# A change to a kernel

A Trainium2 kernel in raw Bass. Each change is traced through the code before it is run; then its result is given, and at the end why.

## The inputs

From the reference program:

~~~python
kernel_name = 'mk_seq_postln_d2_jaxref_r8_1ad02a'
~~~

The reference program's inputs, by name, type and shape:

~~~text
L0_attn_x: float32 [4, 512, 256]
L0_attn_Wq: float32 [256, 256]
L0_attn_Wk: float32 [256, 256]
L0_attn_Wv: float32 [256, 256]
L0_attn_Wo: float32 [256, 256]
L0_attn_Wb: float32 [256, 16]
L0_ffn_amp_w: float32 [256, 256]
L0_ffn_amp_b: float32 [256]
L0_ffn_ph_w: float32 [256, 256]
L0_ffn_ph_b: float32 [256]
L0_ffn_ent_w: float32 [2, 256, 1024]
L0_ffn_ent_b: float32 [2, 1024]
L0_ffn_ent_pw: float32 [2, 1024, 256]
L0_ffn_ent_pb: float32 [2, 256]
L0_ffn_path_w: float32 [2, 2, 256, 256]
L0_ffn_path_b: float32 [2, 2, 256]
L0_ffn_phase: float32 [2, 2, 256]
L0_ffn_ln3_g: float32 [2, 256]
L0_ffn_ln3_b: float32 [2, 256]
L0_ffn_ln4_g: float32 [2, 256]
L0_ffn_ln4_b: float32 [2, 256]
L1_attn_c_attn_w: float32 [288, 256]
L1_attn_c_attn_b: float32 [288]
L1_attn_c_proj_w: float32 [256, 256]
L1_attn_c_proj_b: float32 [256]
L1_ffn_Wg: float32 [256, 8]
L1_ffn_W: float32 [8, 256, 256]
L1_ffn_b: float32 [8, 256]
~~~

## The kernel

This version passes the check below. Parts that the changes do not touch are left out, as marked.

~~~python
import itertools
from contextlib import ExitStack
import numpy as np
import concourse.bass as bass
from concourse import mybir
ALU = mybir.AluOpType
ACT = mybir.ActivationFunctionType
AX = mybir.AxisListType
F32 = mybir.dt.float32
BF16 = mybir.dt.bfloat16
I32 = mybir.dt.int32
P = 128
B, N, D, H = 4, 512, 256, 16
HD = D // H
# ... lines 15 to 22 left out
SCALE = HD ** -0.5
# ... lines 24 to 43 left out
def phase_qkv(nc, g):
    with ExitStack() as ctx:
# ... lines 46 to 64 left out
        ps = g.ps
# ... lines 66 to 93 left out
        def _(act):
# ... lines 95 to 114 left out
            def exp(q):
                be = g.beta[:, q * G4:(q + 1) * G4, :]
                act.wait_ge(v_sb, (q + 1) * G4)
                nc.scalar.activation(be, be, ACT.Exp, scale=-1.0).then_inc(bexp, 1)
# ... lines 119 to 290 left out
    ps = g.ps
# ... lines 292 to 309 left out
        tmp = sb("update", [P, 64 * H2])
# ... lines 311 to 493 left out
                c = s // 2
                for f in range(2):
                    if s:
                        pe.wait_ge(is_ok[f], s)
                    for q in range(2):
                        for j in range(4):
                            r = slice(SLOT * j, SLOT * j + SLOT)
                            last = nc.tensor.matmul(ps[:, 4 * f + j, WB * q:WB * (q + 1)], UW[r, 2 * f + q, c, :], IS[r, f, q, :, :].rearrange("p b e -> p (b e)"), start=True, stop=True)
                    last.then_inc(vn_ps[f], 1)
                if s + 1 < NB2:
                    for f in range(2):
                        pe.wait_ge(vn_ok[f], s + 1)
                        for q in range(2):
                            for j in range(4):
                                last = nc.tensor.matmul(ps[SLOT * j:SLOT * j + SLOT, 4 * f, 2 * WB + WB * q:2 * WB + WB * (q + 1)], g.KBP[:, c, 4 * (2 * f + q) + j, :],
                                                        VA[:, s % NV, f, j, q, :, :].rearrange("p b e -> p (b e)"), start=True, stop=True)
                        last.then_inc(su_ps[f], 1)
        @block.vector
        def _(dve):
            def state(s, f):
                dve.wait_ge(su_ps[f], s)
                if s > 1:
                    dve.wait_ge(is_ok[f], s - 1)
                st = IS[:, f, :, :, :].rearrange("p q b e -> p (q b e)")
                nc.vector.scalar_tensor_tensor(out=st, in0=ps[:, 4 * f, 2 * WB:4 * WB], scalar=eye[:, HD:HD + 1], in1=st, op0=ALU.mult, op1=ALU.add).then_inc(is_ok[f], 1)
            for s in range(NB2):
                for f in range(2):
                    if s:
                        state(s, f)
                for f in range(2):
                    dve.wait_ge(vn_ps[f], s + 1)
                    if s >= NV:
                        dve.wait_ge(vc_ok, B * ((s - NV) // 2 + 1))
                    nc.vector.tensor_tensor(VA[:, s % NV, f, :, :, :, :].rearrange("p j q b e -> p j q (b e)"), ps[:, 4 * f:4 * f + 4, 0:2 * WB].rearrange("p j (q n) -> p j q n", q=2),
                                            bcast(own[:, s % 2, :], [[0, 4], [0, 2], [1, WB]]), ALU.mult).then_inc(vn_ok[f], 1)
        @block.scalar
        def _(act):
            for i in range(2):
                heads_stored(act, g, i)
            act.wait_ge(ones_ok, 1)
            load_heads(act, g, 1)
        @block.gpsimd
        def _(pool):
            def chunk(c):
                for f in range(2):
                    pool.wait_ge(vn_ok[f], 2 * c + 2)
                if c >= 2:
                    pool.wait_ge(vc_out[c % 2], 16 * B * (c // 2))
                for b in range(B):
                    r = slice(R * b, R * b + R)
                    out = VC[r, c % 2, :, 0:HD].rearrange("p (f q j) e -> p f j q e", f=2, q=2)
                    for f in range(2):
                        v0, v1 = (VA[r, (2 * c + i) % NV, f, :, :, b, :] for i in range(2))
                        last = nc.gpsimd.tensor_tensor(out[:, f, :, :, :], v0, v1, ALU.add)
                        if f == 1:
                            last.then_inc(vc_ok, 1)
            nc.gpsimd.memset(g.KS[:, :, :, :], 1.0).then_inc(ones_ok, 1)
            for i in range(2):
                heads_stored(pool, g, i)
            pool.wait_ge(ones_ok, 1)
            for c in range(NT):
                chunk(c)
                if c in (6, 8):
                    x = c - 6
                    pool.dma_start(g.QS[:, 0, x:x + 2, :], g.heads_d[0].rearrange("p (x b n) -> p x b n", x=HG, b=B)[:, x:x + 2, 0, :]).then_inc(g.heads_ld[0], 16)
                if 10 <= c < 14:
                    load_keys(pool, g, 0, c - 10)
        @block.sync
        def _(sp):
            sp.dma_start(g.maskq[:, :], g.maskq_d).then_inc(mask_ld, 16)
            for c in range(NT):
                for b in range(B):
                    sp.wait_ge(vc_ok, B * c + b + 1)
                    sp.dma_start(g.VN[R * (c % 4):R * (c % 4) + R, b, c // 4, :], VC[R * b:R * b + R, c % 2, :, :].rearrange("p h e -> p (h e)")).then_inc(vc_out[c % 2], 16)
            for i in range(2):
                sp.wait_ge(vc_out[i], 16 * B * NT // 2)
            sp.wait_ge(mask_ld, 16)
KEYS = [[(0, 0)], [(1, 512), (3, 896)], [(2, 1024)]]
SPAN = [(0, 512), (512, 512), (1024, 256)]
ROWS = [[(3, 0)], [(1, 0)], [(1, 0)], [(3, 0)], [(2, 0), (0, 384)], [(2, 0), (0, 384)]]
# ... lines 574 to 583 stand in the diff
PV_NEEDS = [max(SCORE_POS[u] for u in range(UNITS) for kb, _ in KEYS[u // 2] if kb * P < q1) + 1 for _, q0, q1 in PV_TURNS]
def row_unit(n):
    return [(n // UNITS, ROW_SEQ[n % UNITS])] if n < UNITS * NGRP else []
SCORE_AT, ROW_AT = {}, {}
for _n in range(LEAD):
    for _i in range(2):
        ROW_AT[_n // UNITS, ROW_SEQ[_n % UNITS], _i] = len(ROW_AT)
    if _n == UNITS - 1:
        ROW_AT[0, UNITS, 0] = len(ROW_AT)
for _G in range(NGRP):
    for _k in range(UNITS):
        for _i in range(2):
            if _i == 0 or SCORE_ORDER[_k] not in ONE_BANK:
                SCORE_AT[_G, SCORE_ORDER[_k], _i] = len(SCORE_AT)
            for _H, _u in row_unit(LEAD + UNITS * _G + _k):
                ROW_AT[_H, _u, _i] = len(ROW_AT)
        if _k == MAXT_AT and _G + 1 < NGRP:
            ROW_AT[_G + 1, UNITS, 0] = len(ROW_AT)
        for _x, _t in enumerate(PV_TURNS):
            if _t[0] == _k and _G:
                SCORE_AT[_G - 1, UNITS, _x] = len(SCORE_AT)
for _x in range(len(PV_TURNS)):
    SCORE_AT[NGRP - 1, UNITS, _x] = len(SCORE_AT)
def load_heads(eng, g, b):
    eng.dma_start(g.QS[:, b % g.NS, :, :], g.heads_d[0].rearrange("p (x b n) -> p x b n", x=HG, b=B)[:, :, b, :]).then_inc(g.heads_ld[b], 16)
    for j in range(4):
        load_keys(eng, g, b, j)
def load_keys(eng, g, b, j):
    r = slice(SLOT * j + HD, SLOT * j + 2 * HD)
    eng.dma_start(g.KS[r, b % g.NS, :, :], g.heads_d[1, r].rearrange("p (x b n) -> p x b n", x=HG, b=B)[:, :, b, :]).then_inc(g.heads_ld[b], 16)
def phase_attention(nc, g, name, OT, QT, KT, streamed, max_row, va):
    with ExitStack() as ctx:
        sb = lambda n, s, d=F32: ctx.enter_context(nc.sbuf_tensor(f"{name}_{n}", s, d))
        sem = semaphores(nc, ctx, f"{name}_")
        ps = g.ps
        PT = sb("probs", [P, 2, 4, PTW])
        QM = sb("q_and_max", [P, 2, N])
        mx = sb("neg_max_rows", [P, 2, 4, P])
        junk = sb("masked_scores", [P, 4, N], BF16)
        zero_ok, row_ps, row_ok = sem("max_rows_zeroed"), sem("score_rows_psum"), sem("score_rows_read")
        e_ps, x_ok, p_ok, pv_ok = sem("scoresT_psum"), sem("score_bank_read"), sem("masked_probs"), sem("pv_done")
        block = ctx.enter_context(nc.Block())
        def e_bank(G, u, i):
            return SCORE_AT[G, u, 0 if u in ONE_BANK else i] % 4
        def row_bank(G, u, i):
            return 4 + ROW_AT[G, u, i] % 4
        @block.sync
        def _(sp):
            if streamed:
                for b in range(g.NS, B):
                    sp.wait_ge(e_ps, 2 * UNITS * HG * (b - g.NS + 1))
                    load_heads(sp, g, b)
                    if b == g.NS:
                        load_early_ffn_weights(sp, g)
        @block.tensor
        def _(pe):
            def scoresT(G, u, i, part):
                b, gq, j = G // HG, G % HG, 2 * (u % 2) + i
                if part == 0 and (G, u, i) in SCORE_AT:
                    if SCORE_AT[G, u, i] >= 4:
                        pe.wait_ge(x_ok, SCORE_AT[G, u, i] - 3)
                    if u == SCORE_ORDER[0] and i == 0:
                        pe.wait_ge(row_ok, ROW_AT[G, UNITS, 0] + 1)
                kb, o = KEYS[u // 2][part]
                o -= SPAN[u // 2][0] - (i * SPAN[u // 2][1] if u in ONE_BANK else 0)
                w = N - kb * P
                r = slice(SLOT * j, SLOT * j + SLOT)
                mm = nc.tensor.matmul(ps[:, e_bank(G, u, i), o:o + w], KT(b, gq)[r, kb * P:(kb + 1) * P], QM[r, G % 2, kb * P:N], start=True, stop=True)
                if part == len(KEYS[u // 2]) - 1:
                    mm.then_inc(e_ps, 1)
            def rows(G, u, i, part):
                b, gq, j = G // HG, G % HG, 2 * (u % 2) + i
                if part == 0:
                    if ROW_AT[G, u, i] >= 4:
                        pe.wait_ge(row_ok, ROW_AT[G, u, i] - 3)
                    if streamed and u == ROW_SEQ[0] and i == 0 and gq == 0:
                        pe.wait_ge(g.heads_ld[b], 16 * (5 if b else 6))
                t, o = ROWS[u][part]
                w = (t + 1) * P
                r = slice(SLOT * j, SLOT * j + SLOT)
                mm = nc.tensor.matmul(ps[:, row_bank(G, u, i), o:o + w], QT(b, gq)[r, t * P:(t + 1) * P], KT(b, gq)[r, 0:w], start=True, stop=True)
                if part == len(ROWS[u]) - 1:
                    mm.then_inc(row_ps, 1)
            def maxT(G):
                pe.wait_ge(row_ok, max(ROW_AT[G, UNITS, 0] - 3, ROW_AT[G, ROW_SEQ[-1], 1] + 1))
                for t in range(4):
                    last = nc.tensor.transpose(ps[:, row_bank(G, UNITS, 0), t * P:(t + 1) * P], mx[:, G % 2, t, :], g.idf[:, :])
                last.then_inc(row_ps, 1)
            def pv(G, x):
                b, gq = G // HG, G % HG
                _, q0, q1 = PV_TURNS[x]
                pe.wait_ge(p_ok, 2 * UNITS * G + 2 * PV_NEEDS[x])
                pe.wait_ge(x_ok, SCORE_AT[G, UNITS, x] - 3)
                blocks = [kb for kb in range(4) if kb * P < q1]
                for kb in blocks:
                    lo = max(q0, kb * P)
                    o = PT_AT[kb] - kb * P
                    for j in range(4):
                        last = nc.tensor.matmul(ps[SLOT * j:SLOT * j + SLOT, e_bank(G, UNITS, x), lo:q1], va(b, kb, 4 * gq + j), PT[:, G % 2, j, o + lo:o + q1],
                                                start=(kb == 0), stop=(kb == blocks[-1]))
                last.then_inc(pv_ok, 1)
            def step(S, row):
                for part in range(2):
                    for i in range(2):
                        for G, u in S:
                            if part < len(KEYS[u // 2]):
                                scoresT(G, u, i, part)
                        for G, u in row:
                            if part < len(ROWS[u]):
                                rows(G, u, i, part)
            pe.wait_ge(zero_ok, 1)
            for n in range(LEAD):
                step([], row_unit(n))
                if n == UNITS - 1:
                    maxT(0)
            for G in range(NGRP):
                for k in range(UNITS):
                    step([(G, SCORE_ORDER[k])], row_unit(LEAD + UNITS * G + k))
                    if k == MAXT_AT and G + 1 < NGRP:
                        maxT(G + 1)
                    for x, turn in enumerate(PV_TURNS):
                        if turn[0] == k and G:
                            pv(G - 1, x)
            for x in range(len(PV_TURNS)):
                pv(NGRP - 1, x)
        @block.vector
        def _(dve):
            nc.vector.memset(mx[:, :, :, :], 0.0).then_inc(zero_ok, 1)
            dve.wait_ge(zero_ok, 1)
            for n, (G, u, i) in enumerate(ROW_AT):
                b, gq = G // HG, G % HG
                dve.wait_ge(row_ps, n + 1)
                if u < UNITS:
                    c = SLOT * (2 * (u % 2) + i) + max_row
                    for t, o in ROWS[u]:
                        w = (t + 1) * P
                        last = nc.vector.tensor_tensor_reduce(out=junk[:, n % 4, o:o + w], in0=ps[:, row_bank(G, u, i), o:o + w], in1=g.maskq[:, N - w:N], scale=-1.0,
                                                              scalar=3.0e38, op0=ALU.add, op1=ALU.min, accum_out=mx[:, G % 2, t, c:c + 1])
                    last.then_inc(row_ok, 1)
                else:
                    if G >= 2:
                        dve.wait_ge(e_ps, 2 * UNITS * (G - 1))
                    nc.vector.tensor_tensor(QM[:, G % 2, :], QT(b, gq), ps[:, row_bank(G, UNITS, 0), :], ALU.add).then_inc(row_ok, 1)
        @block.scalar
        def _(act):
            for n, (G, u, i) in enumerate(SCORE_AT):
                b, gq = G // HG, G % HG
                if u < UNITS:
                    heads = 2 if u in ONE_BANK else 1
                    act.wait_ge(e_ps, 2 * UNITS * G + 2 * SCORE_POS[u] + i + heads)
                    if u == SCORE_ORDER[0] and i == 0 and G >= 2:
                        act.wait_ge(pv_ok, len(PV_TURNS) * (G - 1))
                    o, w = SPAN[u // 2]
                    h = 2 * (u % 2) + i
                    nc.scalar.activation(PT[:, G % 2, h:h + heads, o:o + w], ps[:, e_bank(G, u, i), 0:heads * w].rearrange("p (h n) -> p h n", h=heads), ACT.Exp, scale=SCALE).then_inc(x_ok, 1)
                else:
                    _, q0, q1 = PV_TURNS[i]
                    act.wait_ge(pv_ok, len(PV_TURNS) * G + i + 1)
                    nc.scalar.copy(OT[:, gq, q0 // R:q1 // R, R * b:R * b + R], ps[:, e_bank(G, UNITS, i), q0:q1].rearrange("p (c i) -> p c i", i=R)).then_inc(x_ok, 1)
        @block.gpsimd
        def _(pool):
            for G in range(NGRP):
                for u in SCORE_ORDER:
                    for part, (kb, o) in enumerate(KEYS[u // 2]):
                        if part == 0:
                            pool.wait_ge(x_ok, SCORE_AT[G, u, 0 if u in ONE_BANK else 1] + 1)
                        d = PT[:, G % 2, 2 * (u % 2):2 * (u % 2) + 2, o:o + P]
                        last = nc.gpsimd.affine_select(out=d, in_=d, pattern=[[0, 2], [1, P]], compare_op=ALU.is_ge, fill=0.0, base=0, channel_multiplier=-1)
                    last.then_inc(p_ok, 2)
class LayerNorm:
    def __init__(self, nc, ctx, name, eps):
        self.nc = nc
        sb = lambda n, s: ctx.enter_context(nc.sbuf_tensor(f"{name}_{n}", s, F32))
        sem = semaphores(nc, ctx, f"{name}_")
        self.eps = eps
        self.st, self.mv, self.sd, self.rs = sb("stats", [P, 4, 6]), sb("mean_var", [P, 4, 2]), sb("std", [P, 4, 1]), sb("rstd", [P, 4, 1])
        self.nm, self.nm_ok = sb("neg_mean_rstd", [P, 4, 1]), sem("neg_mean_rstd_ok")
        self.st_ok, self.mv_ok, self.sd_ok, self.rs_ok, self.y_ok = sem("stats_ok"), sem("mean_var_ok"), sem("std_ok"), sem("rstd_ok"), sem("normalized")
    def stats(self, dve, n, x):
        nc, s = self.nc, n % 4
        if n >= 4:
            dve.wait_ge(self.y_ok, n - 3)
        nc.vector.bn_stats(self.st[:, s, :], x).then_inc(self.st_ok, 1)
    def mean_var(self, dve, n):
        dve.wait_ge(self.st_ok, n + 1)
        self.nc.vector.bn_aggr(self.mv[:, n % 4, :], self.st[:, n % 4, :]).then_inc(self.mv_ok, 1)
    def std(self, act, n):
        act.wait_ge(self.mv_ok, n + 1)
        if n >= 4:
            act.wait_ge(self.rs_ok, n - 3)
        self.nc.scalar.activation(self.sd[:, n % 4, :], self.mv[:, n % 4, 1:2], ACT.Sqrt, bias=self.eps).then_inc(self.sd_ok, 1)
    def rstd(self, dve, n):
        dve.wait_ge(self.sd_ok, n + 1)
        self.nc.vector.reciprocal(self.rs[:, n % 4, :], self.sd[:, n % 4, :]).then_inc(self.rs_ok, 1)
    def shift(self, dve, n):
        s = n % 4
        dve.wait_ge(self.rs_ok, n + 1)
        self.nc.vector.scalar_tensor_tensor(out=self.nm[:, s, :], in0=self.mv[:, s, 0:1], scalar=-1.0, in1=self.rs[:, s, :],
                                            op0=ALU.mult, op1=ALU.mult).then_inc(self.nm_ok, 1)
    def apply_act(self, act, n, out, x):
        s = n % 4
        act.wait_ge(self.nm_ok, n + 1)
        self.nc.scalar.activation(out, x, ACT.Identity, scale=self.rs[:, s, :], bias=self.nm[:, s, :]).then_inc(self.y_ok, 1)
    def apply(self, dve, n, out, x):
        s = n % 4
        dve.wait_ge(self.rs_ok, n + 1)
        self.nc.vector.tensor_scalar(out, x, self.mv[:, s, 0:1], self.rs[:, s, :], ALU.subtract, ALU.mult).then_inc(self.y_ok, 1)
def phase_out_proj(nc, g, OT):
    with ExitStack() as ctx:
        sb = lambda n, s, d=F32: ctx.enter_context(nc.sbuf_tensor(f"l1p_{n}", s, d))
        sem = semaphores(nc, ctx, "l1p_")
        ps = g.ps
        W, bias = g.cpT, g.cpb
        rec, on, onT = sb("inv_sum", [P, 2, H]), sb("heads", [P, 2, D]), sb("headsT", [P, 2, KD, P])
        o_ps, rec_ok, on_ok, t_ps, t_sb, y_ps, u_ok, b_ok = (sem("rows_psum"), sem("inv_sum_ok"), sem("heads_ok"), sem("headsT_psum"), sem("headsT_sbuf"),
                                                           sem("proj_psum"), sem("residual_added"), sem("bias_added"))
        zero, zero_ok = sb("zeros", [P, ZW]), sem("zeros_ok")
        gate_ld, x_ps, x_sb = sem("gate_loaded"), sem("xT_psum"), sem("xT_sbuf")
        ln = LayerNorm(nc, ctx, "l1p", g.eps[:, 0:1])
        block = ctx.enter_context(nc.Block())
        LAG = 7
        @block.sync
        def _(sp):
            sp.dma_start(g.Wg[:, :, :], g.d["L1_ffn_Wg"].rearrange("(k p) n -> p k n", p=P)).then_inc(gate_ld, 16)
            sp.wait_ge(zero_ok, 1)
            for i in range(NZERO):
                sp.dma_start(bass.AP(tensor=g.sorted_d.tensor, offset=g.sorted_d.offset + i * P * ZW, ap=[[ZW, P], [1, ZW]]), zero[:, :]).then_inc(g.zero_st, 16)
            sp.dma_start(g.route[:, :], g.route_d).then_inc(g.route_ld, 16)
            sp.dma_start(g.be[:, :], g.d["L1_ffn_b"]).then_inc(g.we_ld, 16)
            for e in range(E):
                sp.dma_start(g.We[:, :, e, :], g.d["L1_ffn_W"][e].rearrange("(k p) n -> p k n", p=P)).then_inc(g.we_ld, 16)
            sp.wait_ge(gate_ld, 16)
            sp.wait_ge(g.zero_st, 16 * NZERO)
        @block.tensor
        def _(pe):
            def rows(c):
                if c >= 2:
                    pe.wait_ge(on_ok, c - 1)
                for q in range(HG):
                    last = nc.tensor.transpose(ps[:, c % 2, q * P:(q + 1) * P], OT[:, q, c, :], g.idf[:, :])
                last.then_inc(o_ps, 1)
            def headsT(c):
                pe.wait_ge(on_ok, c + 1)
                if c >= 2:
                    pe.wait_ge(t_sb, c - 1)
                for k in range(KD):
                    last = nc.tensor.transpose(ps[:, 2 + c % 2, k * P:(k + 1) * P], on[:, c % 2, k * P:(k + 1) * P], g.idf[:, :])
                last.then_inc(t_ps, 1)
            def project(c):
# ... lines 833 to 867 left out
        def _(dve):
            def heads(c):
# ... lines 870 to 881 left out
            for c in range(NT + 4):
                if c < NT:
                    heads(c)
# ... lines 885 to 942 left out
def phase_proj_weights(nc, g, OT):
    KF = 4 * D // P
    with ExitStack() as ctx:
        sb = lambda n, s, d=F32: ctx.enter_context(nc.sbuf_tensor(f"l0p_{n}", s, d))
        sem = semaphores(nc, ctx, "l0p_")
        ps = g.ps
        W = sb("wo", [P, KD, D])
        rec, on, onT = sb("inv_sum", [P, 2, H]), sb("heads", [P, 2, D]), sb("headsT", [P, 2, KD, P])
# ... lines 951 to 1161 left out
        def _(dve):
            def heads(c):
# ... lines 1164 to 1170 left out
            def tile(c):
# ... lines 1172 to 1176 left out
                if c < NT:
                    heads(c)
# ... lines 1179 to 1408 left out
def phase_ffn(nc, g):
    with ExitStack() as ctx:
        sb = lambda n, s, d=F32: ctx.enter_context(nc.sbuf_tensor(f"ffn_{n}", s, d))
        sem = semaphores(nc, ctx, f"ffn_")
        ps = g.ps
# ... lines 1414 to 1419 left out
        S, sT = sb("deviations", [P, NT, SLOT]), sb("deviationsT", [P, 2, P])
# ... lines 1421 to 1525 left out
        def _(act):
# ... lines 1527 to 1561 left out
            def sine(q):
# ... lines 1563 to 1565 left out
                nc.scalar.activation(Z[:, gs, D:], Z[:, gs, D:], ACT.Sin, scale=-PI, bias=pih[:, 0:1]).then_inc(sn_ok, 1)
            def squares(c):
                b = 4 + 2 * (c % 2)
                act.wait_ge(m_ps, c + 1)
                for s, src in enumerate((ps[:, b, 0:D], ps[:, b, D:2 * D], ps[:, b + 1, 0:D])):
# ... lines 1571 to 1574 left out
                    nc.scalar.activation(junk[:, s, :], src, ACT.Square, scale=1.0 / 16, accum_out=nrm[:, c, s:s + 1]).then_inc(sq_ok, 1)
# ... lines 1576 to 1578 left out
            def last_std(c):
                act.wait_ge(y_ps, c + 1)
                nc.scalar.activation(junk[:, 3, :], ps[:, y_bank(c), 0:D], ACT.Square, scale=1.0 / 16, accum_out=nrm[:, c, 3:4]).then_inc(y_sq, 1)
# ... lines 1582 to 1759 left out
        ps = g.ps
        q_ps, q_sb, v_ps, v_ok, one = sem("qT_psum"), sem("qT_sbuf"), sem("v_psum"), sem("v_ok"), sem("ones")
# ... lines 1762 to 1799 left out
def phase_moe(nc, g):
    with ExitStack() as ctx:
        sb = lambda n, s, d=F32: ctx.enter_context(nc.sbuf_tensor(f"moe_{n}", s, d))
        sem = semaphores(nc, ctx, f"moe_")
        ps = g.ps
        We, be, XR, rt = g.We, g.be, g.XR, g.route
        lim, below, tile_no, row_no, before = (rt[:, ROUTE[i]:ROUTE[i + 1]] for i in range(5))
# ... lines 1807 to 1816 left out
        xs, row = sb("sorted_rows", [P, NTS, XW]), sb("row_int", [P, NTS], I32)
# ... lines 1818 to 1884 left out
        def _(act):
            act.wait_ge(gt, 3)
            nc.scalar.activation(pr[:, :, :], lg[:, :, :], ACT.Exp).then_inc(ex_ok, 1)
# ... lines 1888 to 1989 left out
def program(nc, g, upto=99):
    with ExitStack() as ctx:
        sb = lambda n, s, d=F32: ctx.enter_context(nc.sbuf_tensor(n, s, d))
        g.ps = ctx.enter_context(nc.psum_tensor("psum", [P, 8, 512], F32))
# ... lines 1994 to 2023 left out
        part = lambda i: g.rows32k[:, late[i]:late[i + 1]]
        g.xT1 = part(0).rearrange("p (k b n) -> p k b n", k=KD, b=B)
        g.wq = part(1).rearrange("p (k x j e) -> p k x j e", k=KD, x=HG + 1, j=4)
        g.cpT, g.VA1 = part(2).rearrange("p (k n) -> p k n", k=KD), part(3).rearrange("p (t e) -> p t e", e=2 * HD)
# ... lines 2028 to 2109 left out
~~~

## The check

Each version is built for the chip and then run in the instruction-level simulator with its race detector on. The run must end, and the outputs must be finite and agree with the reference within bounds. A version can fail by a data race, a semaphore race, a deadlock, NaN or inf, wrong values, a read of memory that it has not written, or a refusal by the build. The simulator fills memory that was never written with NaN and refuses most reads of bytes that still belong to an earlier tile.

## Change 1, to the kernel above

~~~diff
--- before.py
+++ after.py
@@ -574,10 +574,10 @@
 UNITS = 6
 PTW = 1280
 PT_AT = [0, 512, 1024, 896]
-SCORE_ORDER = [4, 3, 2, 5, 0, 1]
-ROW_SEQ = [2, 5, 4, 1, 0, 3]
-ONE_BANK = ()
-PV_TURNS = [(2, 0, 256), (5, 256, 512)]
+SCORE_ORDER = [0, 1, 2, 3, 4, 5]
+ROW_SEQ = [0, 1, 2, 3, 4, 5]
+ONE_BANK = (4, 5)
+PV_TURNS = [(1, 0, 256), (3, 256, 512)]
 LEAD = 9
 MAXT_AT = 3
 SCORE_POS = {u: i for i, u in enumerate(SCORE_ORDER)}
~~~

### Trace

1. Diff, in order. `SCORE_ORDER` becomes 0..5: order of score units, `SCORE_POS`, `SCORE_AT`, score banks 0-3, `e_ps`/`x_ok`/`p_ok` counts. `ROW_SEQ` becomes 0..5: `ROW_AT`, row banks 4-7, `row_ps`/`row_ok`. `ONE_BANK = (4, 5)`: units 4 and 5 put two heads in one bank, read by one activation. `PV_TURNS` moves to k=1 and k=3: `SCORE_AT[G, 6, x]`, `PV_NEEDS`. `LEAD` 9 and `MAXT_AT` 3 stay.

2. Row numbering. The lead gives group 0 indices 0-11, maxT(0) 12, and group 1 units 0-2 indices 13-18. With G=0: k0 unit 3 is 19,20; k1 unit 4 is 21,22; k2 unit 5 is 23,24; k3 is (2,0) at 25,26; then maxT(1) is 27. Does maxT come after its last row unit? It waits for max(24, 24+1)=25, and index 24 is already issued. At G=14, k=3, n=96 yields no row; group 15 ended at k=2. This closes.

3. Does a row of G+2 overwrite `mx[:, G % 2]` before maxT(G) reads it? Row 25 waits for `row_ps` 26, past the 13 that maxT(0) gives. `ROWS[u]` is indexed by u, so each head still gets t=0..3 in any order. `QM` for G>=2 waits for `e_ps` 12*(G-1), all scores through G-2, issued long before. No cycle.

4. Score numbering. G=0: units 0-3 are 0-7, unit 4 is 8, unit 5 is 9. G=1: 10,11 / 12,13 / pv0 14 / 15,16 / 17,18 / pv1 19 / 20 / 21. From then on it is 12 per group; group 15 ends at 189, and its pv turns are 190 and 191. The PE code issues step, maxT, pv in that same order. Each index gives one `x_ok`, so the wait for index-3 frees exactly the same bank. The omitted wait for i=1 of units 4 and 5 is covered by the i=0 wait for that bank.

5. Is `e_ps` counted correctly for paired heads? PE still gives 2 per unit. ACT waits 12G+2*4+0+2 for unit 4, both heads. Pool waits on `SCORE_AT[G,u,0]+1`. `p_ok` gains 2 per unit. This closes.

6. PV turns. For q1=256 blocks 0 and 1 are in units 0-3, so the need is 4; for 512 it is 6. pv(0,0) waits for `p_ok` 8 and `x_ok` 11. ACT can reach 13 from scores already issued. pv(15,1) waits for `p_ok` 192, the full total. Reuse of PT at G>=2 waits for `pv_ok` 2*(G-1), whose turns were issued in group G-1. No deadlock and no overwrite.

7. Shapes. Unit 4: o = 1024-(1024-256i), giving 0 and 256, w=256, ending at 512, one bank. The activation is [P,2,256] into `PT[:, G % 2, h:h+2, 1024:1280]`. Legal. Does the second `start=True` harm head 0? It clears bits, not data, and nothing later accumulates there. Values close.

8. Are the two matmuls of a paired unit allowed in one bank? `r = slice(SLOT * j, SLOT * j + SLOT)` with j=2*(u%2)+i. Unit 4 uses partitions 0-31 for i=0 and 32-63 for i=1: row tiles 0 and 1. Unit 5 uses row tiles 2 and 3. Both outputs cover all 128 partitions of bank 0 (G=0, index 8), columns 0-255 and 256-511. The Trainium skill, in "PSUM — Partial Sum Buffer", says different row tiles must not access one bank at the same time, that software must order them, and that disjoint columns do not help.

9. What stands between them? In `step`, scoresT i=0, rows i=0, scoresT i=1. The row matmul may wait for `row_ok`, which says nothing about completion of the score matmul. No semaphore is waited on for the first score matmul: its `e_ps` increment is waited on only by ACT, DVE and SP. In group 15 there are no rows, so they are adjacent. "TensorE: Matmul & The Clock Gate" states that matmuls in distinct row groups run concurrently, with starts about 4 ns apart; ordered ends do not keep their writes apart. Before the change each i had its own bank, as the printed `vn_ps` matmuls give each j its own bank. Two-part units keep one row tile per bank. This one does not close.

10. PV matmuls share a bank across j but use distinct column tiles and quadrants with full contraction, which is permitted.

11. Weighing: counts, banks, shapes and buffer reuse all hold, so a deadlock or wrong values in the simulator are unlikely. The one fault is the unordered pair of row tiles writing one PSUM bank, first met at unit 4 of group 0. Whether the race detector models conflict within TensorE is the doubt. The forecast is a PSUM bank conflict.

Verdict before the run: it fails with a data race (chance of passing: 42 in 100).

### Result

The version failed with a data race.

~~~text
PsumBankConflict: PSUM bank conflict (core 0): PE WRITE(psum) and the earlier PE WRITE(psum) both use PSUM bank 0, partitions 0-31, and nothing orders them: the earlier instruction is PE instruction #1799 and engine PE is only synchronized with PE instructions through #1788. PSUM collision: two Tensor Engine matmuls from different row tiles (stationary operands at SBUF partitions 0 and 32, tiling mode 32x128) write the same PSUM bank quadrant (partitions 0-127 and 0-127) without ordering. The PE array runs different row tiles of one tiling mode concurrently; on trn2 this is NRT error 1004 (PSUM_COLLISION) at 4 or more fp32 columns per matmul and silently wrong sums at 1-2 columns.
Prior Instruction I-3906 :  PE Matmult wait:S[l0_score_bank_read]>=5 out=[dt.float32@psum_set:[[4096, 128], [1, 256]]] in=[dt.float32@l0_q_and_max_set+256:[[1024, 32], [1, 256]], dt.float32@kb_heads_set+256:[[4096, 32], [1, 128]]] start_tensor_calc=True stop_tensor_calc=True tile_size=(32, 128) tile_position=(0, 0)  update:S[l0_scoresT_psum]++1
Current Instruction I-3909 :  PE Matmult out=[dt.float32@psum_set+256:[[4096, 128], [1, 256]]] in=[dt.float32@l0_q_and_max_set+33024:[[1024, 32], [1, 256]], dt.float32@kb_heads_set+131328:[[4096, 32], [1, 128]]] start_tensor_calc=True stop_tensor_calc=True tile_size=(32, 128) tile_position=(32, 0)  update:S[l0_scoresT_psum]++1
~~~

## Trying a fix

Steps 8 and 9 found it: I-3906 (PE #1799) and I-3909 are unit 4's two heads, row tiles 0 and 32, both in bank 0; PE is synchronized only through #1788. A repair must make the second matmul wait for the first's `e_ps` increment, keeping `ONE_BANK`.

~~~diff
--- before.py
+++ after.py
@@ -645,4 +645,6 @@
                     if u == SCORE_ORDER[0] and i == 0:
                         pe.wait_ge(row_ok, ROW_AT[G, UNITS, 0] + 1)
+                if u in ONE_BANK and i:
+                    pe.wait_ge(e_ps, 2 * UNITS * G + 2 * SCORE_POS[u] + 1)
                 kb, o = KEYS[u // 2][part]
                 o -= SPAN[u // 2][0] - (i * SPAN[u // 2][1] if u in ONE_BANK else 0)
~~~

Before unit 4's second head in group 0 the count is 8 for units 0 to 3 plus 1, so the wait for 9 is met exactly by the first head's completion; unit 5 waits for 11. That increment is issued earlier on the same engine and needs nothing later, so no deadlock arises. No count changes. The remaining risk is a fault in the new order or in left-out lines that this conflict hid, which the trace makes unlikely. Chance of passing: 88 in 100.

The patched version passed the check.

The pass confirms that the wait cures the conflict and that the simulator meets no second fault behind it; the patched version was not run on a chip. `ONE_BANK` stays. Given up is the overlap of the first head's score matmul with the second's and with what PE has queued behind the wait. The cause's "must make the second matmul wait for the first's `e_ps` increment" is too strong: an explicit drain on PE between the two would serve. No other printed place needs mending.

## Why change 1 failed

The Trainium skill's page "PSUM — Partial Sum Buffer" gives the rule: different row tiles may not write one bank at the same time, and software must order them. Before the change `ONE_BANK = ()` gave each head its own `SCORE_AT` index, so a unit's two heads had neighbouring, different banks, each with a reader's wait before reuse. For such writes on a chip the same page gives error 1004 at 4 or more fp32 columns per matmul; here each matmul writes 256.

The trace in hindsight. Steps 8 and 9 decided it, and the recount of the deciding index, bank and row tiles holds. The first result settles step 11's doubt: the checker does report conflicts between two Tensor Engine writes. That run stopped at this pair and tested no later count. The patched version, which keeps the change's numbering and shapes, passed, so the simulator found no fault in its counts, bank reuse or values. The group total of 16 rests on `NGRP`, whose line is left out, and step 10 partly on `va`, also unprinted.

To carry over. When a change packs the outputs of several small-contraction matmuls into one PSUM bank, compare the start partitions of their stationary operands. If these are different row tiles of one tiling mode and the outputs share a bank quadrant, disjoint columns and issue order are not enough: look for a completion wait or an explicit drain between them, or separate banks.
